# DLRM tower: embedding lookups, pairwise dot products, three-layer MLP

A Trainium2 kernel in raw Bass, and a series of changes to it. Each change is traced through the code, then its result is given.

The batch of 2048 is cut into eight chunks of 256, handled as four pairs. Tables of 1000 rows are kept on chip as a high and a low part and are looked up by one-hot matmuls into `oh_ps` (and, for the lookups in `EXTRA`, `mlp_ps`); the other tables, and in some pairs the last of the small ones, are gathered by indirect DMA in numbered units and transposed through `tr_ps` into `feat`. The tensor engine forms the pairwise products of a chunk, the scalar and vector engines copy them out, and the sync engine, joined by the scalar engine for half of the last chunk, passes them through `dots_dram` into the layout that the MLP reads. The tensor and scalar engines both walk the step strings in `ORDER`, while the vector engine makes the one-hot parts and runs the third layer. Counting semaphores such as `transposed`, `looked_up_out`, `dots_done`, `dots_stored` and `h2_made` order all engines and guard every reuse of a buffer.

## The inputs

The reference program's inputs, by name, type and shape:

~~~text
r_dense_features: float32 [2048, 128]
ids: int32 [2048, 26]
tbl_0: float32 [1000, 128]
tbl_1: float32 [1000, 128]
tbl_2: float32 [125000, 128]
tbl_3: float32 [1250, 128]
tbl_4: float32 [1000, 128]
tbl_5: float32 [12500, 128]
tbl_6: float32 [12500, 128]
tbl_7: float32 [12500, 128]
tbl_8: float32 [1000, 128]
tbl_9: float32 [1000, 128]
tbl_10: float32 [1000, 128]
tbl_11: float32 [12500, 128]
tbl_12: float32 [1000, 128]
tbl_13: float32 [1250, 128]
tbl_14: float32 [12500, 128]
tbl_15: float32 [12500, 128]
tbl_16: float32 [1000, 128]
tbl_17: float32 [1250, 128]
tbl_18: float32 [12500, 128]
tbl_19: float32 [1000, 128]
tbl_20: float32 [12500, 128]
tbl_21: float32 [1000, 128]
tbl_22: float32 [12500, 128]
tbl_23: float32 [1250, 128]
tbl_24: float32 [1000, 128]
tbl_25: float32 [1000, 128]
W_top1: float32 [607, 512]
b_top1: float32 [512]
W_top2: float32 [512, 256]
b_top2: float32 [256]
W_top3: float32 [256, 1]
~~~

## The kernel

This version passes the check below.

~~~python
import concourse.bass as bass
from concourse import mybir
from concourse.alu_op_type import AluOpType as ALU
from contextlib import ExitStack
import itertools
B, F, D = 2048, 26, 128
ROWS = [1000, 1000, 125000, 1250, 1000, 12500, 12500, 12500, 1000, 1000, 1000, 12500, 1000,
        1250, 12500, 12500, 1000, 1250, 12500, 1000, 12500, 1000, 12500, 1250, 1000, 1000]
N1, N2 = 512, 256
P = 128
NF = F + 1
SMALL = min(ROWS)
LOOKUPS = (12, 12, 11, 11)
NO = min(LOOKUPS)
ONEHOT = [f for f in range(F) if ROWS[f] == SMALL][:max(LOOKUPS)]
GATHERED = [f for f in range(F) if f not in ONEHOT]
CH = 256
TILES = CH // P
NCH = B // CH
BOTH = 2 * CH
NPAIR = NCH // 2
Q = 4
NI = NF
QS = CH // Q
PACK = 2
TILE = P // (Q // PACK)
ALONE = len(GATHERED) // 2
UNITS = 2 * ALONE + 1
UNIT = [GATHERED[2 * u:2 * u + 2] for u in range(ALONE)]
ODD = ONEHOT[NO]
RING = 6
RPP = 8
TP = SMALL // RPP
PARTS = 4
PROWS = RPP // PARTS
PLACES = 3
IDSLOTS = 6
RAWS = 8
GPU = 8
GUNITS = QS // GPU
NJ = NF - 1
PAIRS = NF * (NF - 1) // 2
DIST = NF // 2
ZC = -(-PAIRS // P)
ZR = PAIRS // ZC
ZI = ZR // DIST
LAYER2 = 4
EXTRA = (LOOKUPS[0] + 2, LOOKUPS[0] + 3)
HALF = RPP * D // 2
WARM = 24
FIRST = ("i0 a0 b0 i1 s1 l0 c0 i2 s2 l1 c1 i3 s3 r0 l2 c2 i4 s4 r1 l3 c3 i5 s5 r2 l4 c4 s6 i6 r3 l5 c5 s7 i7 r4 "
         "l6 c6 s8 i8 r5 l7 c7 s9 i9 r6 f l8 c8 s10 i10 l9 c9 s11 i11 r8 l10 c10 j0 l11 c11 r9 e0 e1 e2 e3 r10 j1 "
         "e4 e5 g j2 e6 e7 r11 j3 j4 j5")
SECOND = ("l0 q12 l1 q13 l2 l3 q14 d0 d1 d2 d3 d4 d5 d6 c0 d7 c1 c2 c3 r0 o0 o1 o2 r1 o3 r2 o4 i6 "
          "l4 c4 r3 i7 l5 c5 r4 i8 l6 c6 r5 l7 c7 i9 l8 c8 r6 i10 f l9 c9 i11 l10 c10 r8 l11 c11 r9 "
          "j0 m0 g m1 e0 e1 r10 e2 e3 e4 e5 e6 e7 r11 m2 j1 r12 m3 j2 j3 m4 r13 j4 j5")
LEAD = "l1 r0 o0 o1 r1 d0 d1 d2 d3 d4 d5 d6 c0 d7 c1 r2 o2 r3 o3 o4 r4 "
THIRD = ("l0 q14 " + LEAD + "l2 c2 l3 c3 r5 i6 l4 c4 r6 i7 l5 c5 i8 r7 f l6 c6 i9 l7 c7 r8 i10 l8 c8 r9 l9 c9 l10 c10 "
         "r10 j0 m0 g m1 r11 e0 e1 e2 e3 r12 e4 e5 e6 e7 r13 m2 j1 m3 r14 j2 j3 m4 j4 j5")
LAST = ("l0 " + LEAD + "l2 c2 l3 c3 r5 i6 l4 c4 r6 i7 l5 c5 i8 r7 f l6 c6 i9 l7 c7 r8 i10 l8 c8 r9 l9 c9 r10 g l10 c10 "
        "r11 m0 m1 r12 e0 e1 e2 e3 e4 e5 e6 e7")
TAIL = "k2 q13 k3 k4 q14 d0 d1 d2 d3 d4 d5 d6 d7 o0 o1 o2 o3 o4 m0 m1 m2 m3 m4"
ORDER = [FIRST, SECOND, THIRD, LAST, TAIL]
WEIGHT_DMAS = ZC + 6
DMA = 16
def steps(order):
    return [(step[0], int(step[1:] or 0)) for step in order.split()]
def looked(j):
    return sum(LOOKUPS[:j])
def has_odd(j):
    return LOOKUPS[j] == NO
def unit_no(j, u):
    return UNITS * j - sum(not has_odd(i) for i in range(j)) + u - (not has_odd(j) and u > ALONE)
def pair(row):
    i, d = divmod(row, DIST)
    if i == NF - 1:
        return NJ - DIST + d, NF - 1
    i, j = divmod(i * (NJ + 1) + d + 1, NJ)
    return min(i, j), max(i, j)
assert sorted(pair(row) for row in range(PAIRS)) == [(a, b) for a in range(NF) for b in range(a + 1, NF)]
Z_DMAS = ZC + 2
def dlrm_tower(nc, dense_t, dense_f, idx, ids_t, tables, w1, b1, w2, b2, w3, y):
    fp32, fp32r, i32, i16 = mybir.dt.float32, mybir.dt.float32r, mybir.dt.int32, mybir.dt.int16
    ACT = mybir.ActivationFunctionType
    dots_dram = nc.dram_tensor("dots_scratch", (2, NI * (NJ + 1), CH), fp32, kind="Internal").ap()
    ctx = ExitStack()
    with ctx:
        def sb(name, shape, dt):
            return ctx.enter_context(nc.sbuf_tensor(name, shape, dt))
        def ps(name, shape, dt):
            return ctx.enter_context(nc.psum_tensor(name, shape, dt))
        def sem(name):
            return ctx.enter_context(nc.semaphore(name))
        feat = sb("feat", [P, 2, CH, NF], fp32)
        table_hi = sb("table_hi", [P, NO + 1, RPP * D], fp32r)
        table_lo = sb("table_lo", [P, NO + 1, RPP * D], fp32r)
        onehot = sb("onehot", [P, PLACES, PROWS, BOTH], fp32r)
        ids_bc = sb("ids_bc", [P, IDSLOTS, BOTH], i16)
        rows = sb("rows", [P, RING, 2, TILES, D], fp32)
        dense_sb = sb("dense_sb", [P, CH], fp32)
        idx_sb = sb("idx_sb", [P, 2, UNITS * 2 * TILES], i32)
        dots = sb("dots", [P, PACK * NJ * QS], fp32)
        zt = sb("zt", [P, ZC + 1, CH], fp32)
        w1_sb = sb("w1_sb", [P, ZC + 1, N1], fp32)
        w2_sb = sb("w2_sb", [P, N1 // P, N2], fp32)
        w3_sb = sb("w3_sb", [P, N2], fp32)
        b1_sb = sb("b1_sb", [P, N1 // P], fp32)
        b2_sb = sb("b2_sb", [P, N2], fp32)
        h1 = sb("h1", [P, N1 // P, CH], fp32)
        h2 = sb("h2", [P, TILES, N2], fp32)
        y_sb = sb("y_sb", [P, B // P], fp32)
        row_i = sb("row_i", [P, 1], i32)
        row_f = sb("row_f", [P, 1], fp32)
        ident = sb("ident", [P, P], fp32)
        diag = h1[:, 2, 0:P].bitcast(i32)
        w1_dense2 = h1[:, 0:2, :].rearrange("p a b -> p (a b)")
        def raw_table(u):
            slot = u % RAWS
            if slot < 3:
                return dots[:, slot * RPP * D:(slot + 1) * RPP * D]
            if slot == 3:
                return zt[:].rearrange("p c b -> p (c b)")
            if slot == 4:
                return h1[:].rearrange("p c b -> p (c b)")
            if slot == 7:
                return w2_sb[:].rearrange("p c n -> p (c n)")
            return w1_sb[:, 2 * (slot - 5):2 * (slot - 4), :].rearrange("p c n -> p (c n)")
        tr_ps = ps("tr_ps", [P, 2, 2, CH], fp32)
        oh_ps = ps("oh_ps", [P, 2, BOTH], fp32)
        dot_ps = ps("dot_ps", [P, 2, 512], fp32)
        mlp_ps = ps("mlp_ps", [P, 2, 512], fp32)
        idx_loaded = [sem(f"idx_loaded{p}") for p in range(2)]
        ids_loaded = [sem(f"ids_loaded{s}") for s in range(IDSLOTS)]
        rows_loaded = [sem(f"rows_loaded{s}") for s in range(RING)]
        dense_loaded = sem("dense_loaded")
        table_loaded = [sem(f"table_loaded{u}") for u in range(NO + 1)]
        dense_out = sem("dense_out")
        weights_loaded = sem("weights_loaded")
        iotas_made = sem("iotas_made")
        ids_shifted = sem("ids_shifted")
        row_f_made = sem("row_f_made")
        ident_made = sem("ident_made")
        warmed = sem("warmed")
        half_loaded = sem("half_loaded")
        half_hi_made = sem("half_hi_made")
        half_lo_made = sem("half_lo_made")
        hi_made = sem("hi_made")
        lo_made = sem("lo_made")
        w1_summed = sem("w1_summed")
        onehot_made = sem("onehot_made")
        onehot_read = sem("onehot_read")
        transposed = sem("transposed")
        transposed_out = sem("transposed_out")
        looked_up_out = sem("looked_up_out")
        dots_done = sem("dots_done")
        dots_out_act = sem("dots_out_act")
        dots_out_dve = sem("dots_out_dve")
        dots_stored = sem("dots_stored")
        last_stored = sem("last_stored")
        z_loaded = [sem(f"z_loaded{p}") for p in range(2)]
        l1_done = sem("l1_done")
        h1_made = sem("h1_made")
        l2_done = sem("l2_done")
        h2_made = sem("h2_made")
        y_made = sem("y_made")
        y_stored = sem("y_stored")
        def onehot_part(m, part):
            return onehot[0:TP, (PARTS * m + part) % PLACES]
        def lookup_out(m):
            if m in EXTRA:
                return mlp_ps[:, EXTRA.index(m), :]
            return oh_ps[:, m % 2, :]
        def feat_view(par, fs):
            v = feat[:, par].rearrange("p b f -> p f b")
            return v[:, fs[0] + 1:fs[-1] + 2:max(fs[-1] - fs[0], 1)]
        def unit_view(u):
            if u == ALONE:
                return feat[:, :, :, ODD + 1]
            return feat_view(int(u > ALONE), UNIT[u % (ALONE + 1)])
        def spare(a, b):
            return feat[:, 0].rearrange("p b f -> p (b f)")[:, a:b]
        def z_of(n):
            if n >= NCH - 2:
                z = n - (NCH - 2)
                return spare(z * (ZC + 1) * CH, (z + 1) * (ZC + 1) * CH).rearrange("p (c b) -> p c b", b=CH)
            return zt[:]
        def dots_of(n):
            if n == NCH - 1:
                return spare(2 * (ZC + 1) * CH, 2 * (ZC + 1) * CH + PACK * NJ * QS)
            return dots[:]
        def dot_rows(t):
            return slice(TILE * t, TILE * t + PACK * NI)
        def dot_copy(n, v, t):
            dst = dots_of(n)[dot_rows(t)].rearrange("p (x g) -> p x g", g=QS)[:, :, v * GPU:(v + 1) * GPU]
            src = dot_ps[dot_rows(t), v % 2, 0:GPU * PACK * NJ].rearrange("p (g x) -> p x g", g=GPU)
            return dst, src
        def store_quarter(engine, n, q):
            products = dots_dram[n % 2, 0:NI * NJ, :].rearrange("(i j) b -> i j b", j=NJ)
            row = TILE * (q // PACK) + NI * (q % PACK)
            own = dots_of(n)[row:row + NI].rearrange("p (k j g) -> p k j g", k=PACK, j=NJ)
            engine.dma_start(products[:, :, q * QS:(q + 1) * QS], own[:, q % PACK]
                             ).then_inc(last_stored if n == NCH - 1 else dots_stored, DMA)
        block = ctx.enter_context(nc.Block())
        @block.sync
        def _(sp):
            def load_idx(j):
                if j >= 2:
                    sp.wait_ge(transposed, unit_no(j - 1, 0))
                sp.dma_start(idx_sb[:, j % 2, :], idx[j]).then_inc(idx_loaded[j % 2], DMA)
            def load_ids(m):
                if m >= IDSLOTS:
                    sp.wait_ge(onehot_made, PARTS * (m - IDSLOTS + 1))
                sp.dma_start(ids_bc[:, m % IDSLOTS, :], ids_t[m]).then_inc(ids_loaded[m % IDSLOTS], DMA)
            def load_dense(n):
                if n:
                    sp.wait_ge(dense_out, n)
                sp.dma_start(dense_sb[:], dense_f[n]).then_inc(dense_loaded, DMA)
            def load_first_table():
                raw = raw_table(0)
                src = tables[ONEHOT[0]].rearrange("(r c) d -> r (c d)", c=RPP)
                for half in range(2):
                    cs = slice(half * HALF, (half + 1) * HALF)
                    loaded = table_loaded[0] if half else half_loaded
                    sp.dma_start(raw[0:120, cs], src[0:120, cs]).then_inc(loaded, DMA)
                    sp.dma_start(raw[120:TP, cs], src[120:TP, cs]).then_inc(loaded, DMA)
            def load_table(u):
                raw = raw_table(u)
                src = tables[ONEHOT[u]].rearrange("(r c) d -> r (c d)", c=RPP)
                if u >= RAWS:
                    sp.wait_ge(lo_made, u - RAWS + 1)
                if u == 4:
                    sp.wait_ge(ident_made, 1)
                sp.dma_start(raw[0:120], src[0:120]).then_inc(table_loaded[u], DMA)
                sp.dma_start(raw[120:TP], src[120:TP]).then_inc(table_loaded[u], DMA)
            def store_products(n):
                sp.wait_ge(dots_out_act, GUNITS * (n + 1))
                sp.wait_ge(dots_out_dve, GUNITS * (n + 1))
                for q in range(Q if n < NCH - 1 else Q // 2):
                    store_quarter(sp, n, q)
            def make_z(n):
                z = z_of(n)
                loaded = z_loaded[n % 2]
                if 0 < n < NCH - 2:
                    sp.wait_ge(l1_done, N1 // P * n)
                sp.dma_start(z[:, ZC, :], dense_t[n]).then_inc(loaded, DMA)
                if n == NCH - 1:
                    sp.wait_ge(last_stored, Q * DMA)
                else:
                    sp.wait_ge(dots_stored, Q * DMA * (n + 1))
                for c in range(ZC):
                    i0, m = c * ZI, min(ZI, NF - 1 - c * ZI)
                    runs = dots_dram[n % 2, i0 * (NJ + 1) + 1:(i0 + m) * (NJ + 1) + 1, :]
                    sp.dma_start(z[0:m * DIST, c, :],
                                 runs.rearrange("(i d) b -> i d b", d=NJ + 1)[:, 0:DIST, :]
                                 ).then_inc(loaded, DMA)
                sp.dma_start(z[ZR - DIST:ZR, ZC - 1, :], dots_dram[n % 2, NI * NJ - DIST:NI * NJ, :]
                             ).then_inc(loaded, DMA)
            load_idx(0)
            load_first_table()
            for u in range(1, IDSLOTS):
                load_ids(u)
                load_table(u)
            for u in range(IDSLOTS, RAWS):
                load_table(u)
            load_dense(0)
            load_idx(1)
            for u in range(RAWS, NO + 1):
                load_table(u)
                load_ids(u - RAWS + IDSLOTS)
            for u in range(NO + 1 - RAWS + IDSLOTS, NO + 1):
                load_ids(u)
            load_dense(1)
            for u in range(3):
                load_ids(looked(1) + u)
            sp.wait_ge(lo_made, RAWS)
            for c in range(ZC):
                sp.dma_start(w1_sb[0:ZR, c, :], w1[D + c * ZR:D + (c + 1) * ZR, :]).then_inc(weights_loaded, DMA)
            sp.dma_start(w1_sb[:, ZC, :], w1[0:D, :]).then_inc(weights_loaded, DMA)
            sp.dma_start(w1_dense2, w1[D + PAIRS:, :]).then_inc(weights_loaded, DMA)
            sp.dma_start(w2_sb[:], w2.rearrange("(c p) n -> p c n", p=P)).then_inc(weights_loaded, DMA)
            sp.dma_start(w3_sb[:], w3.broadcast_to([P, N2])).then_inc(weights_loaded, DMA)
            sp.dma_start(b1_sb[:], b1).then_inc(weights_loaded, DMA)
            sp.dma_start(b2_sb[:], b2.broadcast_to([P, N2])).then_inc(weights_loaded, DMA)
            for j in range(NPAIR):
                n = 2 * j
                if j:
                    store_products(n - 1)
                    for u in range(IDSLOTS, NO - 2):
                        load_ids(looked(j) + u)
                    make_z(n - 1)
                    for u in range(NO - 2, LOOKUPS[j]):
                        load_ids(looked(j) + u)
                    load_dense(n + 1)
                if j < NPAIR - 1:
                    for u in range(0 if j else 3, IDSLOTS):
                        load_ids(looked(j + 1) + u)
                store_products(n)
                make_z(n)
                if j < NPAIR - 1:
                    load_dense(n + 2)
                if j < NPAIR - 2:
                    load_idx(j + 2)
            store_products(NCH - 1)
            make_z(NCH - 1)
            sp.wait_ge(y_made, TILES * NCH)
            sp.dma_start(y, y_sb[:]).then_inc(y_stored, DMA)
            sp.wait_ge(y_stored, DMA)
        @block.gpsimd
        def _(pool):
            nc.gpsimd.iota(row_i[:], [[1, 1]], base=0, channel_multiplier=-RPP)
            nc.gpsimd.iota(diag, [[1, P]], base=0, channel_multiplier=-1).then_inc(iotas_made, 1)
            for j, u in itertools.product(range(NPAIR), range(UNITS)):
                if u == ALONE and not has_odd(j):
                    continue
                i = unit_no(j, u)
                if u == 0:
                    pool.wait_ge(idx_loaded[j % 2], DMA * (j // 2 + 1))
                if i >= RING:
                    pool.wait_ge(transposed, i - RING + 1)
                for k in range(2):
                    f = ODD if u == ALONE else UNIT[u % (ALONE + 1)][k]
                    for t in range(TILES):
                        x = (2 * u + k) * TILES + t
                        nc.gpsimd.indirect_dma_start(
                            rows[:, i % RING, k, t, :], None, tables[f],
                            bass.IndirectOffsetOnAxis(ap=idx_sb[:, j % 2, x:x + 1], axis=0),
                        ).then_inc(rows_loaded[i % RING], DMA)
        @block.scalar
        def _(act):
            def split_first_hi(half):
                cs = slice(half * HALF, (half + 1) * HALF)
                act.wait_ge(table_loaded[0] if half else half_loaded, 2 * DMA)
                nc.scalar.activation(table_hi[0:TP, 0, cs], raw_table(0)[0:TP, cs], ACT.Copy
                                     ).then_inc(hi_made if half else half_hi_made, 1)
            def split_hi(u):
                act.wait_ge(table_loaded[u], 2 * DMA)
                nc.scalar.activation(table_hi[0:TP, u, :], raw_table(u)[0:TP], ACT.Copy).then_inc(hi_made, 1)
            def shift_ids(m):
                act.wait_ge(ids_loaded[m % IDSLOTS], DMA * (m // IDSLOTS + 1))
                ids = ids_bc[:, m % IDSLOTS, :]
                nc.scalar.activation(ids, ids, ACT.Identity, bias=row_f[:, 0:1]).then_inc(ids_shifted, 1)
            def dense_to_feat(n):
                act.wait_ge(dense_loaded, DMA * (n + 1))
                nc.scalar.activation(feat_view(n % 2, [-1])[:, 0], dense_sb[:], ACT.Copy).then_inc(dense_out, 1)
            def transposed_to_feat(j, u):
                i = unit_no(j, u)
                act.wait_ge(transposed, i + 1)
                nc.scalar.activation(unit_view(u), tr_ps[:, i % 2], ACT.Copy).then_inc(transposed_out, 1)
            def looked_up_to_feat(j, u):
                m = looked(j) + u
                act.wait_ge(onehot_read, PARTS * (m + 1))
                if j:
                    act.wait_ge(dots_done, 2 * j * GUNITS)
                both = feat[:, :, :, ONEHOT[u] + 1]
                nc.scalar.activation(both, lookup_out(m).rearrange("p (c b) -> p c b", c=2), ACT.Copy
                                     ).then_inc(looked_up_out, 1)
            def dots_to_sbuf(n, v):
                act.wait_ge(dots_done, n * GUNITS + v + 1)
                if v == 0 and 0 < n < NCH - 1:
                    act.wait_ge(dots_stored, Q * DMA * n)
                nc.scalar.activation(*dot_copy(n, v, 0), ACT.Copy).then_inc(dots_out_act, 1)
            def relu1(n, x):
                if n == 0 and x == 0:
                    act.wait_ge(weights_loaded, WEIGHT_DMAS * DMA)
                    act.wait_ge(w1_summed, 1)
                act.wait_ge(l1_done, n * (N1 // P) + x + 1)
                nc.scalar.activation(h1[:, x, :], mlp_ps[:, x % 2, 0:CH], ACT.Relu,
                                     bias=b1_sb[:, x:x + 1]).then_inc(h1_made, 1)
            act.dma_start(ids_bc[:, 0, :], ids_t[0]).then_inc(ids_loaded[0], DMA)
            act.wait_ge(iotas_made, 1)
            nc.scalar.activation(row_f[:], row_i[:], ACT.Copy).then_inc(row_f_made, 1)
            act.wait_ge(row_f_made, 1)
            for j in range(NPAIR + 1):
                n = 2 * j
                for kind, x in steps(ORDER[j]):
                    if kind == "i":
                        shift_ids(looked(j) + x)
                    if kind == "j":
                        shift_ids(looked(j + 1) + x)
                    if kind in "ab":
                        split_first_hi("ab".index(kind))
                    if kind == "s":
                        split_hi(x)
                    if kind == "c":
                        looked_up_to_feat(j, x)
                    if kind == "r":
                        transposed_to_feat(j, x)
                    if kind == "q":
                        transposed_to_feat(j - 1, x)
                    if kind == "f":
                        dense_to_feat(n)
                    if kind == "g":
                        dense_to_feat(n + 1)
                    if kind == "d":
                        dots_to_sbuf(n - 1, x)
                    if kind == "e":
                        dots_to_sbuf(n, x)
                    if kind in "kom" and x < LAYER2:
                        relu1(n - 3 + "kom".index(kind), x)
                    if kind == "d" and n == NCH and x == GUNITS - 1:
                        act.wait_ge(dots_out_act, GUNITS * NCH)
                        act.wait_ge(dots_out_dve, GUNITS * NCH)
                        for q in range(Q // 2, Q):
                            store_quarter(act, NCH - 1, q)
        @block.vector
        def _(dve):
            dve.wait_ge(iotas_made, 1)
            nc.vector.tensor_scalar(ident[:], diag, 0.0, None, ALU.is_equal).then_inc(ident_made, 1)
            def split_first_lo(half):
                cs = slice(half * HALF, (half + 1) * HALF)
                dve.wait_ge(hi_made if half else half_hi_made, 1)
                nc.vector.tensor_tensor(table_lo[0:TP, 0, cs], raw_table(0)[0:TP, cs],
                                        table_hi[0:TP, 0, cs].bitcast(fp32), ALU.subtract
                                        ).then_inc(lo_made if half else half_lo_made, 1)
            def split_lo(u):
                dve.wait_ge(hi_made, u + 1)
                nc.vector.tensor_tensor(table_lo[0:TP, u, :], raw_table(u)[0:TP],
                                        table_hi[0:TP, u, :].bitcast(fp32), ALU.subtract).then_inc(lo_made, 1)
            def make_part(m, part):
                if part == 0:
                    dve.wait_ge(ids_shifted, m + 1)
                if PARTS * m + part >= PLACES:
                    dve.wait_ge(onehot_read, PARTS * m + part + 1 - PLACES)
                for c in range(PROWS):
                    last = nc.vector.tensor_scalar(onehot_part(m, part)[:, c, :], ids_bc[0:TP, m % IDSLOTS, :],
                                                   float(part * PROWS + c), None, ALU.is_equal)
                last.then_inc(onehot_made, 1)
            def dots_to_sbuf(n):
                for v in range(GUNITS):
                    dve.wait_ge(dots_done, n * GUNITS + v + 1)
                    if v == 0 and 0 < n < NCH - 1:
                        dve.wait_ge(dots_stored, Q * DMA * n)
                    nc.vector.tensor_copy(*dot_copy(n, v, 1)).then_inc(dots_out_dve, 1)
            def layer3(n):
                if n:
                    dve.wait_ge(y_made, n * TILES)
                for t in range(TILES):
                    dve.wait_ge(l2_done, n * TILES + t + 1)
                    nc.vector.tensor_tensor(h2[:, t, :], mlp_ps[:, t, 0:N2], b2_sb[:], ALU.add).then_inc(h2_made, 1)
                for t in range(TILES):
                    dve.wait_ge(h2_made, n * TILES + t + 1)
                    nc.vector.scalar_tensor_tensor(h2[:, t, :], h2[:, t, :], 0.0, w3_sb[:], ALU.max, ALU.mult,
                                                   accum_out=y_sb[:, n * TILES + t:n * TILES + t + 1]
                                                   ).then_inc(y_made, 1)
            make_part(0, 0)
            split_first_lo(0)
            make_part(0, 1)
            split_first_lo(1)
            make_part(0, 2)
            make_part(0, 3)
            for u in range(1, NO + 1):
                split_lo(u)
                for part in range(PARTS):
                    make_part(u, part)
            for j in range(NPAIR):
                n = 2 * j
                lead = PARTS * (4 if j == 1 else 2)
                if j:
                    for i in range(PLACES, lead + PLACES):
                        make_part(looked(j) + i // PARTS, i % PARTS)
                    dots_to_sbuf(n - 1)
                    layer3(n - 2)
                    for i in range(lead + PLACES, LOOKUPS[j] * PARTS):
                        make_part(looked(j) + i // PARTS, i % PARTS)
                if j < NPAIR - 1:
                    for i in range(PLACES):
                        make_part(looked(j + 1) + i // PARTS, i % PARTS)
                dots_to_sbuf(n)
                if j == 0:
                    dve.wait_ge(weights_loaded, WEIGHT_DMAS * DMA)
                    nc.vector.tensor_tensor(w1_sb[:, ZC, :], w1_sb[:, ZC, :], w1_dense2, ALU.add
                                            ).then_inc(w1_summed, 1)
                elif j < NPAIR - 1:
                    layer3(n - 1)
            layer3(NCH - 3)
            dots_to_sbuf(NCH - 1)
            for n in range(NCH - 2, NCH):
                layer3(n)
        @block.tensor
        def _(pe):
            def transposes(j, u):
                i = unit_no(j, u)
                pe.wait_ge(rows_loaded[i % RING], DMA * TILES * 2 * (i // RING + 1))
                if i == 0:
                    pe.wait_ge(ident_made, 1)
                if i >= 2:
                    pe.wait_ge(transposed_out, i - 1)
                for k in range(2):
                    for t in range(TILES):
                        last = nc.tensor.transpose(tr_ps[:, i % 2, k, t * P:(t + 1) * P], rows[:, i % RING, k, t, :],
                                                   ident[:])
                last.then_inc(transposed, 1)
            def lookup(j, u):
                m = looked(j) + u
                if m == 0:
                    pe.wait_ge(half_hi_made, 1)
                    pe.wait_ge(half_lo_made, 1)
                elif j == 0:
                    pe.wait_ge(hi_made, u + 1)
                    pe.wait_ge(lo_made, u + 1)
                if m in EXTRA:
                    pe.wait_ge(warmed, 1)
                elif m >= 2:
                    pe.wait_ge(looked_up_out, m - 1 - 2 * (m - 2 in EXTRA))
                for part in range(PARTS):
                    if m == 0 and part == PARTS // 2:
                        pe.wait_ge(hi_made, 1)
                        pe.wait_ge(lo_made, 1)
                    pe.wait_ge(onehot_made, PARTS * m + part + 1)
                    for table in (table_hi, table_lo):
                        for c in range(PROWS):
                            row = part * PROWS + c
                            last = nc.tensor.matmul(lookup_out(m), table[0:TP, u, row * D:(row + 1) * D],
                                                    onehot_part(m, part)[:, c, :],
                                                    start=(table is table_hi and row == 0),
                                                    stop=(table is table_lo and row == RPP - 1))
                    last.then_inc(onehot_read, 1)
            def dot_products(n, v):
                if v == 0:
                    pe.wait_ge(transposed_out, unit_no(n // 2, UNITS if n % 2 else ALONE + has_odd(n // 2)))
                    pe.wait_ge(looked_up_out, looked(n // 2 + 1))
                    pe.wait_ge(dense_out, n + 1)
                if n or v >= 2:
                    pe.wait_ge(dots_out_act, n * GUNITS + v - 1)
                    pe.wait_ge(dots_out_dve, n * GUNITS + v - 1)
                for gi in range(GPU):
                    for t in range(Q // PACK):
                        b0 = Q * (v * GPU + gi) + PACK * t
                        batches = feat[:, n % 2, b0:b0 + PACK, :]
                        last = nc.tensor.matmul(dot_ps[dot_rows(t), v % 2, gi * PACK * NJ:(gi + 1) * PACK * NJ],
                                                batches.rearrange("p q f -> p (q f)"),
                                                batches[:, :, 0:NJ],
                                                start=True, stop=True)
                last.then_inc(dots_done, 1)
            def layer1(n, x):
                if x == 0:
                    pe.wait_ge(z_loaded[n % 2], DMA * Z_DMAS * (n // 2 + 1))
                    if n == 0:
                        pe.wait_ge(weights_loaded, WEIGHT_DMAS * DMA)
                        pe.wait_ge(w1_summed, 1)
                        pe.wait_ge(looked_up_out, EXTRA[-1] + 1)
                if x < 2 and n:
                    pe.wait_ge(h2_made, n * TILES - 1 + x)
                if x >= 2:
                    pe.wait_ge(h1_made, n * (N1 // P) + x - 1)
                for c in range(ZC + 1):
                    m = ZR if c < ZC else P
                    last = nc.tensor.matmul(mlp_ps[:, x % 2, 0:CH], w1_sb[0:m, c, x * P:(x + 1) * P],
                                            z_of(n)[0:m, c, :], start=(c == 0), stop=(c == ZC))
                last.then_inc(l1_done, 1)
            def layer2(n):
                for t in range(TILES):
                    for c in range(N1 // P):
                        if t == 0 and c in (0, N1 // P - 1):
                            pe.wait_ge(h1_made, (N1 // P) * (n + 1) - (c == 0))
                        last = nc.tensor.matmul(mlp_ps[:, t, 0:N2], h1[:, c, t * P:(t + 1) * P],
                                                w2_sb[:, c, :], start=(c == 0), stop=(c == N1 // P - 1))
                    last.then_inc(l2_done, 1)
            pe.wait_ge(ident_made, 1)
            for i in range(WARM):
                last = nc.tensor.transpose(mlp_ps[:, i % 2, 0:P], ident[:], ident[:])
            last.then_inc(warmed, 1)
            for j in range(NPAIR + 1):
                n = 2 * j
                for kind, x in steps(ORDER[j]):
                    if kind == "l":
                        lookup(j, x)
                    if kind == "r":
                        transposes(j, x)
                    if kind == "q":
                        transposes(j - 1, x)
                    if kind == "d":
                        dot_products(n - 1, x)
                    if kind == "e":
                        dot_products(n, x)
                    if kind in "kom" and x < LAYER2:
                        layer1(n - 3 + "kom".index(kind), x)
                    if kind in "kom" and x == LAYER2:
                        layer2(n - 3 + "kom".index(kind))
def kernel(**inputs):
    import numpy as np
    import concourse.bacc as bacc
    from concourse.bass_utils import run_bass_kernel_spmd
    nc = bacc.Bacc("TRN2", target_bir_lowering=False, num_devices=1, dynamic_dma_scratch_size=4096)
    ids = np.ascontiguousarray(inputs["ids"])
    dense = np.asarray(inputs["r_dense_features"])
    ids16 = ids.view(np.int16).reshape(B, F, -1)[:, :, 0]
    def grouped(a):
        return a.reshape(Q, QS, -1).transpose(1, 0, 2).reshape(CH, -1)
    def rows_of(n, fs):
        return grouped(ids[n * CH:(n + 1) * CH, fs]).reshape(TILES, P, -1).transpose(1, 2, 0).reshape(P, -1)
    idx = np.stack([np.concatenate([rows_of(n, GATHERED), rows_of(n, [ODD]), rows_of(n + 1, [ODD]),
                                    rows_of(n + 1, GATHERED)], 1) for n in range(0, NCH, 2)])
    looked_up = np.concatenate([np.concatenate([grouped(ids16[n * CH:(n + 1) * CH, ONEHOT[:LOOKUPS[n // 2]]]).T
                                                for n in (2 * j, 2 * j + 1)], 1) for j in range(NPAIR)])
    looked_up = np.repeat(looked_up[:, None], P, 1)
    place = {ab: row for row, ab in enumerate((a, b) for a in range(NF) for b in range(a + 1, NF))}
    order = np.r_[0:D, [D + place[pair(row)] for row in range(PAIRS)], D + PAIRS:2 * D + PAIRS]
    arrays = {
        "dense_t": dense.reshape(NCH, CH, D).transpose(0, 2, 1),
        "dense_f": np.stack([grouped(dense[n * CH:(n + 1) * CH]).T for n in range(NCH)]),
        "idx": idx,
        "ids_t": looked_up,
    }
    for f in range(F):
        arrays[f"tbl_{f}"] = inputs[f"tbl_{f}"]
    arrays["W_top1"], arrays["W_top2"] = np.asarray(inputs["W_top1"])[order], inputs["W_top2"]
    arrays["b_top1"] = np.asarray(inputs["b_top1"]).reshape(-1, P).T
    for name in ("b_top2", "W_top3"):
        arrays[name] = np.asarray(inputs[name]).reshape(1, N2)
    arrays = {name: np.ascontiguousarray(a) for name, a in arrays.items()}
    aps = {name: nc.dram_tensor(name + "_dram", a.shape, mybir.dt.from_np(a.dtype), kind="ExternalInput").ap()
           for name, a in arrays.items()}
    y = nc.dram_tensor("y_dram", (P, B // P), mybir.dt.float32, kind="ExternalOutput").ap()
    dlrm_tower(nc, aps["dense_t"], aps["dense_f"], aps["idx"], aps["ids_t"], [aps[f"tbl_{f}"] for f in range(F)],
               aps["W_top1"], aps["b_top1"], aps["W_top2"], aps["b_top2"], aps["W_top3"], y)
    r = run_bass_kernel_spmd(nc, [{name + "_dram": a for name, a in arrays.items()}], core_ids=[0])
    return r.results[0]["y_dram"].T.reshape(B, 1)
~~~

## The check

Each version is built for the chip and then run in the instruction-level simulator with its race detector on. The run must end, and the outputs must be finite and agree with the reference within bounds. A version can fail by a data race (a PSUM bank conflict among them), a semaphore race, a deadlock, NaN or inf, wrong values, a read of memory that it has not written, or a refusal by the build. The simulator fills memory that was never written with NaN and refuses most reads of bytes that still belong to an earlier tile.

## Change 1, to the kernel above

~~~diff
--- before.py
+++ after.py
@@ -10,7 +10,7 @@
 P = 128
 NF = F + 1
 SMALL = min(ROWS)
-LOOKUPS = (12, 12, 11, 11)
+LOOKUPS = (12, 11, 11, 11)
 NO = min(LOOKUPS)
 ONEHOT = [f for f in range(F) if ROWS[f] == SMALL][:max(LOOKUPS)]
 GATHERED = [f for f in range(F) if f not in ONEHOT]
@@ -45,20 +45,20 @@
 ZR = PAIRS // ZC
 ZI = ZR // DIST
 LAYER2 = 4
-EXTRA = (LOOKUPS[0] + 2, LOOKUPS[0] + 3)
+EXTRA = LOOKUPS[0] + 2
 HALF = RPP * D // 2
 WARM = 24
 FIRST = ("i0 a0 b0 i1 s1 l0 c0 i2 s2 l1 c1 i3 s3 r0 l2 c2 i4 s4 r1 l3 c3 i5 s5 r2 l4 c4 s6 i6 r3 l5 c5 s7 i7 r4 "
-         "l6 c6 s8 i8 r5 l7 c7 s9 i9 r6 f l8 c8 s10 i10 l9 c9 s11 i11 r8 l10 c10 j0 l11 c11 r9 e0 e1 e2 e3 r10 j1 "
+         "l6 c6 s8 i8 r5 l7 c7 s9 i9 r6 f l8 c8 s10 i10 l9 c9 s11 i11 r8 l10 c10 r9 j0 l11 c11 e0 e1 e2 e3 r10 j1 "
          "e4 e5 g j2 e6 e7 r11 j3 j4 j5")
-SECOND = ("l0 q12 l1 q13 l2 l3 q14 d0 d1 d2 d3 d4 d5 d6 c0 d7 c1 c2 c3 r0 o0 o1 o2 r1 o3 r2 o4 i6 "
-          "l4 c4 r3 i7 l5 c5 r4 i8 l6 c6 r5 l7 c7 i9 l8 c8 r6 i10 f l9 c9 i11 l10 c10 r8 l11 c11 r9 "
-          "j0 m0 g m1 e0 e1 r10 e2 e3 e4 e5 e6 e7 r11 m2 j1 r12 m3 j2 j3 m4 r13 j4 j5")
-LEAD = "l1 r0 o0 o1 r1 d0 d1 d2 d3 d4 d5 d6 c0 d7 c1 r2 o2 r3 o3 o4 r4 "
-THIRD = ("l0 q14 " + LEAD + "l2 c2 l3 c3 r5 i6 l4 c4 r6 i7 l5 c5 i8 r7 f l6 c6 i9 l7 c7 r8 i10 l8 c8 r9 l9 c9 l10 c10 "
-         "r10 j0 m0 g m1 r11 e0 e1 e2 e3 r12 e4 e5 e6 e7 r13 m2 j1 m3 r14 j2 j3 m4 j4 j5")
-LAST = ("l0 " + LEAD + "l2 c2 l3 c3 r5 i6 l4 c4 r6 i7 l5 c5 i8 r7 f l6 c6 i9 l7 c7 r8 i10 l8 c8 r9 l9 c9 r10 g l10 c10 "
-        "r11 m0 m1 r12 e0 e1 e2 e3 e4 e5 e6 e7")
+SECOND = ("l0 q12 l1 q13 l2 q14 d0 d1 d2 d3 d4 d5 d6 c0 d7 c1 c2 r0 o0 o1 o2 r1 o3 r2 o4 "
+          "r3 i6 l3 c3 r4 i7 l4 c4 r5 i8 l5 c5 i9 l6 c6 r6 i10 l7 c7 r7 f l8 c8 r8 l9 c9 r9 l10 c10 r10 "
+          "j0 m0 g m1 e0 e1 r11 e2 e3 e4 e5 e6 e7 r12 m2 j1 m3 r13 j2 j3 m4 r14 j4 j5")
+LEAD = "l0 l1 r0 o0 o1 r1 d0 d1 d2 d3 d4 d5 d6 c0 d7 c1 r2 o2 r3 o3 o4 r4 "
+THIRD = (LEAD + "l2 c2 l3 c3 r5 i6 l4 c4 r6 i7 l5 c5 i8 r7 f l6 c6 i9 l7 c7 r8 i10 l8 c8 r9 l9 c9 l10 c10 r10 "
+         "j0 m0 g m1 r11 e0 e1 e2 e3 r12 e4 e5 e6 e7 r13 m2 j1 m3 r14 j2 j3 m4 j4 j5")
+LAST = (LEAD + "l2 c2 l3 c3 r5 i6 l4 c4 r6 i7 l5 c5 i8 r7 f l6 c6 i9 l7 c7 r8 i10 l8 c8 r9 l9 c9 r10 g l10 c10 r11 "
+        "m0 m1 r12 e0 e1 e2 e3 e4 e5 e6 e7")
 TAIL = "k2 q13 k3 k4 q14 d0 d1 d2 d3 d4 d5 d6 d7 o0 o1 o2 o3 o4 m0 m1 m2 m3 m4"
 ORDER = [FIRST, SECOND, THIRD, LAST, TAIL]
 WEIGHT_DMAS = ZC + 6
@@ -67,10 +67,8 @@
     return [(step[0], int(step[1:] or 0)) for step in order.split()]
 def looked(j):
     return sum(LOOKUPS[:j])
-def has_odd(j):
-    return LOOKUPS[j] == NO
 def unit_no(j, u):
-    return UNITS * j - sum(not has_odd(i) for i in range(j)) + u - (not has_odd(j) and u > ALONE)
+    return UNITS * j - (j > 0) + u - (j == 0 and u > ALONE)
 def pair(row):
     i, d = divmod(row, DIST)
     if i == NF - 1:
@@ -167,9 +165,9 @@
         def onehot_part(m, part):
             return onehot[0:TP, (PARTS * m + part) % PLACES]
         def lookup_out(m):
-            if m in EXTRA:
-                return mlp_ps[:, EXTRA.index(m), :]
-            return oh_ps[:, m % 2, :]
+            if m == EXTRA:
+                return mlp_ps[:, 0, :]
+            return oh_ps[:, (m - (m > EXTRA)) % 2, :]
         def feat_view(par, fs):
             v = feat[:, par].rearrange("p b f -> p f b")
             return v[:, fs[0] + 1:fs[-1] + 2:max(fs[-1] - fs[0], 1)]
@@ -288,7 +286,7 @@
                     for u in range(IDSLOTS, NO - 2):
                         load_ids(looked(j) + u)
                     make_z(n - 1)
-                    for u in range(NO - 2, LOOKUPS[j]):
+                    for u in range(NO - 2, NO):
                         load_ids(looked(j) + u)
                     load_dense(n + 1)
                 if j < NPAIR - 1:
@@ -310,7 +308,7 @@
             nc.gpsimd.iota(row_i[:], [[1, 1]], base=0, channel_multiplier=-RPP)
             nc.gpsimd.iota(diag, [[1, P]], base=0, channel_multiplier=-1).then_inc(iotas_made, 1)
             for j, u in itertools.product(range(NPAIR), range(UNITS)):
-                if u == ALONE and not has_odd(j):
+                if j == 0 and u == ALONE:
                     continue
                 i = unit_no(j, u)
                 if u == 0:
@@ -454,13 +452,13 @@
                     make_part(u, part)
             for j in range(NPAIR):
                 n = 2 * j
-                lead = PARTS * (4 if j == 1 else 2)
+                lead = PARTS * (3 if j == 1 else 2)
                 if j:
                     for i in range(PLACES, lead + PLACES):
                         make_part(looked(j) + i // PARTS, i % PARTS)
                     dots_to_sbuf(n - 1)
                     layer3(n - 2)
-                    for i in range(lead + PLACES, LOOKUPS[j] * PARTS):
+                    for i in range(lead + PLACES, NO * PARTS):
                         make_part(looked(j) + i // PARTS, i % PARTS)
                 if j < NPAIR - 1:
                     for i in range(PLACES):
@@ -472,9 +470,8 @@
                                             ).then_inc(w1_summed, 1)
                 elif j < NPAIR - 1:
                     layer3(n - 1)
-            layer3(NCH - 3)
             dots_to_sbuf(NCH - 1)
-            for n in range(NCH - 2, NCH):
+            for n in range(NCH - 3, NCH):
                 layer3(n)
         @block.tensor
         def _(pe):
@@ -498,10 +495,10 @@
                 elif j == 0:
                     pe.wait_ge(hi_made, u + 1)
                     pe.wait_ge(lo_made, u + 1)
-                if m in EXTRA:
+                if m == EXTRA:
                     pe.wait_ge(warmed, 1)
                 elif m >= 2:
-                    pe.wait_ge(looked_up_out, m - 1 - 2 * (m - 2 in EXTRA))
+                    pe.wait_ge(looked_up_out, m - 1 - (m in (EXTRA + 1, EXTRA + 2)))
                 for part in range(PARTS):
                     if m == 0 and part == PARTS // 2:
                         pe.wait_ge(hi_made, 1)
@@ -517,7 +514,7 @@
                     last.then_inc(onehot_read, 1)
             def dot_products(n, v):
                 if v == 0:
-                    pe.wait_ge(transposed_out, unit_no(n // 2, UNITS if n % 2 else ALONE + has_odd(n // 2)))
+                    pe.wait_ge(transposed_out, unit_no(n // 2, UNITS if n % 2 else ALONE + (n > 0)))
                     pe.wait_ge(looked_up_out, looked(n // 2 + 1))
                     pe.wait_ge(dense_out, n + 1)
                 if n or v >= 2:
@@ -538,7 +535,7 @@
                     if n == 0:
                         pe.wait_ge(weights_loaded, WEIGHT_DMAS * DMA)
                         pe.wait_ge(w1_summed, 1)
-                        pe.wait_ge(looked_up_out, EXTRA[-1] + 1)
+                        pe.wait_ge(looked_up_out, EXTRA + 1)
                 if x < 2 and n:
                     pe.wait_ge(h2_made, n * TILES - 1 + x)
                 if x >= 2:
~~~

The change cuts the second pair to eleven lookups, keeps one lookup (`EXTRA`) in `mlp_ps`, rewrites the step orders and moves `layer3(NCH - 3)` behind `dots_to_sbuf(NCH - 1)`. Two things are to be checked: whether each `looked_up_out` wait in `lookup` covers the copy of the previous lookup in its `oh_ps` bank, and whether the `h2_made` waits in `layer1` are reached without a circular wait.

`looked(1)` is 12, so `EXTRA` = 14 is the second pair's third lookup, sent to `mlp_ps[:, 0, :]`. `lookup_out` places lookups 12, 13, 15 and 16 in `oh_ps` banks 0, 1, 0 and 1; from 17 on, lookup m follows m - 2. The `c` steps ascend, so a `looked_up_out` count of k covers copies 0 to k - 1. Lookups 15 and 16 await 13 and 14, which covers copies 12 and 13; the others in `oh_ps`, from lookup 2 on, await m - 1, which covers m - 2. `layer1(0, 0)` awaits 15, so copy 14 has left `mlp_ps`.

In `TAIL`, `o0` and `o1` are `layer1(6, 0)` and `layer1(6, 1)`. They await `h2_made` 11 and 12, the additions of `layer3(5)`, which now follow `dots_to_sbuf(7)`. That copy awaits `dots_done` 57 to 64, and `layer3(5)` awaits `l2_done` 11 and 12. The tensor engine issues `k4`, which is `layer2(5)`, and `d0` to `d7` ahead of `o0`, and the copies that `d0` to `d7` await need nothing from `o0`. `layer3(6)` then serves `m0` and `m1` after `o4`, so the chain has no cycle.

Verdict: it passes the check.

Result: the version passed the check.

## Change 2, on top of change 1

~~~diff
--- before.py
+++ after.py
@@ -58,8 +58,8 @@
 THIRD = (LEAD + "l2 c2 l3 c3 r5 i6 l4 c4 r6 i7 l5 c5 i8 r7 f l6 c6 i9 l7 c7 r8 i10 l8 c8 r9 l9 c9 l10 c10 r10 "
          "j0 m0 g m1 r11 e0 e1 e2 e3 r12 e4 e5 e6 e7 r13 m2 j1 m3 r14 j2 j3 m4 j4 j5")
 LAST = (LEAD + "l2 c2 l3 c3 r5 i6 l4 c4 r6 i7 l5 c5 i8 r7 f l6 c6 i9 l7 c7 r8 i10 l8 c8 r9 l9 c9 r10 g l10 c10 r11 "
-        "m0 m1 r12 e0 e1 e2 e3 e4 e5 e6 e7")
-TAIL = "k2 q13 k3 k4 q14 d0 d1 d2 d3 d4 d5 d6 d7 o0 o1 o2 o3 o4 m0 m1 m2 m3 m4"
+        "m0 m1 r12 e0 e1 e2 e3 r13 e4 e5 e6 e7 r14")
+TAIL = "k2 k3 k4 d0 d1 d2 d3 d4 d5 d6 d7 o0 o1 o2 o3 o4 m0 m1 m2 m3 m4"
 ORDER = [FIRST, SECOND, THIRD, LAST, TAIL]
 WEIGHT_DMAS = ZC + 6
 DMA = 16
@@ -154,7 +154,6 @@
         dots_out_act = sem("dots_out_act")
         dots_out_dve = sem("dots_out_dve")
         dots_stored = sem("dots_stored")
-        last_stored = sem("last_stored")
         z_loaded = [sem(f"z_loaded{p}") for p in range(2)]
         l1_done = sem("l1_done")
         h1_made = sem("h1_made")
@@ -192,12 +191,6 @@
             dst = dots_of(n)[dot_rows(t)].rearrange("p (x g) -> p x g", g=QS)[:, :, v * GPU:(v + 1) * GPU]
             src = dot_ps[dot_rows(t), v % 2, 0:GPU * PACK * NJ].rearrange("p (g x) -> p x g", g=GPU)
             return dst, src
-        def store_quarter(engine, n, q):
-            products = dots_dram[n % 2, 0:NI * NJ, :].rearrange("(i j) b -> i j b", j=NJ)
-            row = TILE * (q // PACK) + NI * (q % PACK)
-            own = dots_of(n)[row:row + NI].rearrange("p (k j g) -> p k j g", k=PACK, j=NJ)
-            engine.dma_start(products[:, :, q * QS:(q + 1) * QS], own[:, q % PACK]
-                             ).then_inc(last_stored if n == NCH - 1 else dots_stored, DMA)
         block = ctx.enter_context(nc.Block())
         @block.sync
         def _(sp):
@@ -233,18 +226,18 @@
             def store_products(n):
                 sp.wait_ge(dots_out_act, GUNITS * (n + 1))
                 sp.wait_ge(dots_out_dve, GUNITS * (n + 1))
-                for q in range(Q if n < NCH - 1 else Q // 2):
-                    store_quarter(sp, n, q)
+                products = dots_dram[n % 2, 0:NI * NJ, :].rearrange("(i j) b -> i j b", j=NJ)
+                for q in range(Q):
+                    row = TILE * (q // PACK) + NI * (q % PACK)
+                    own = dots_of(n)[row:row + NI].rearrange("p (k j g) -> p k j g", k=PACK, j=NJ)
+                    sp.dma_start(products[:, :, q * QS:(q + 1) * QS], own[:, q % PACK]).then_inc(dots_stored, DMA)
             def make_z(n):
                 z = z_of(n)
                 loaded = z_loaded[n % 2]
                 if 0 < n < NCH - 2:
                     sp.wait_ge(l1_done, N1 // P * n)
                 sp.dma_start(z[:, ZC, :], dense_t[n]).then_inc(loaded, DMA)
-                if n == NCH - 1:
-                    sp.wait_ge(last_stored, Q * DMA)
-                else:
-                    sp.wait_ge(dots_stored, Q * DMA * (n + 1))
+                sp.wait_ge(dots_stored, Q * DMA * (n + 1))
                 for c in range(ZC):
                     i0, m = c * ZI, min(ZI, NF - 1 - c * ZI)
                     runs = dots_dram[n % 2, i0 * (NJ + 1) + 1:(i0 + m) * (NJ + 1) + 1, :]
@@ -395,11 +388,6 @@
                         dots_to_sbuf(n, x)
                     if kind in "kom" and x < LAYER2:
                         relu1(n - 3 + "kom".index(kind), x)
-                    if kind == "d" and n == NCH and x == GUNITS - 1:
-                        act.wait_ge(dots_out_act, GUNITS * NCH)
-                        act.wait_ge(dots_out_dve, GUNITS * NCH)
-                        for q in range(Q // 2, Q):
-                            store_quarter(act, NCH - 1, q)
         @block.vector
         def _(dve):
             dve.wait_ge(iotas_made, 1)
~~~

The change moves the last pair's units 13 and 14 from `TAIL` into `LAST`, and has the sync engine store all quarters of the last chunk, counted on `dots_stored` in place of `last_stored`. Two things are to be checked: whether each `dots_stored` wait in `make_z` counts only stores up to its own chunk, and whether units 13 and 14 overwrite `feat` only after its earlier readers finish.

Each chunk has `Q` = 4 stores of 16, and `make_z(n)` awaits 64(n + 1) on `dots_stored`. Every store now comes from the sync engine, whose program runs `store_products(n)` before `make_z(n)` and `store_products(n + 1)` after it. While the wait for n stands, exactly 4(n + 1) stores have been issued, and their full sum is the awaited count: 448 for chunk 6, 512 for chunk 7. A later chunk's store cannot stand in for a missing one.

Units 13 and 14 of the last pair write `feat[:, 1]`, last read by `dot_products(5, v)`, the steps `d0` to `d7` near the front of `LAST`. `r13` stands after `e3` and `r14` after `e7`. By then the scalar engine has passed `dots_to_sbuf(5, 7)`, which awaits `dots_done` 48, an increment on the last of those matmuls. The Trainium skill's TensorE page states that matmuls complete in program order, so 48 covers every read. `dot_products(7, 0)` awaits `transposed_out` 59, so units 57 and 58 are in `feat` before chunk 7 is read.

Verdict: it passes the check.

Result: the version passed the check.

## Change 3, on top of change 2

~~~diff
--- before.py
+++ after.py
@@ -154,6 +154,7 @@
         dots_out_act = sem("dots_out_act")
         dots_out_dve = sem("dots_out_dve")
         dots_stored = sem("dots_stored")
+        last_stored = sem("last_stored")
         z_loaded = [sem(f"z_loaded{p}") for p in range(2)]
         l1_done = sem("l1_done")
         h1_made = sem("h1_made")
@@ -191,6 +192,12 @@
             dst = dots_of(n)[dot_rows(t)].rearrange("p (x g) -> p x g", g=QS)[:, :, v * GPU:(v + 1) * GPU]
             src = dot_ps[dot_rows(t), v % 2, 0:GPU * PACK * NJ].rearrange("p (g x) -> p x g", g=GPU)
             return dst, src
+        def store_quarter(engine, n, q):
+            products = dots_dram[n % 2, 0:NI * NJ, :].rearrange("(i j) b -> i j b", j=NJ)
+            row = TILE * (q // PACK) + NI * (q % PACK)
+            own = dots_of(n)[row:row + NI].rearrange("p (k j g) -> p k j g", k=PACK, j=NJ)
+            engine.dma_start(products[:, :, q * QS:(q + 1) * QS], own[:, q % PACK]
+                             ).then_inc(last_stored if n == NCH - 1 else dots_stored, DMA)
         block = ctx.enter_context(nc.Block())
         @block.sync
         def _(sp):
@@ -247,8 +254,7 @@
                 sp.dma_start(z[ZR - DIST:ZR, ZC - 1, :], dots_dram[n % 2, NI * NJ - DIST:NI * NJ, :]
                              ).then_inc(loaded, DMA)
             load_idx(0)
-            load_first_table()
-            for u in range(1, IDSLOTS):
+            for u in range(IDSLOTS):
                 load_ids(u)
                 load_table(u)
             for u in range(IDSLOTS, RAWS):
@@ -388,6 +394,11 @@
                         dots_to_sbuf(n, x)
                     if kind in "kom" and x < LAYER2:
                         relu1(n - 3 + "kom".index(kind), x)
+                    if kind == "d" and n == NCH and x == GUNITS - 1:
+                        act.wait_ge(dots_out_act, GUNITS * NCH)
+                        act.wait_ge(dots_out_dve, GUNITS * NCH)
+                        for q in range(Q // 2, Q):
+                            store_quarter(act, NCH - 1, q)
         @block.vector
         def _(dve):
             dve.wait_ge(iotas_made, 1)
~~~

The change restores `store_quarter`, `last_stored` and the scalar engine's stores of the last chunk, and replaces `load_first_table()` by `load_ids(0)` and `load_table(0)` in the sync engine's loop. Two things are to be checked: whether `half_loaded` reaches the count that `split_first_hi(0)` awaits, and whether `make_z(NCH - 1)` reads `dots_dram` only after every store to it has landed.

`split_first_hi(0)` awaits `half_loaded` 32. The increments of `half_loaded` stand in `load_first_table`, whose call is removed, so the scalar engine would park at `a0`. In the last chunk, the sync engine's loop stores all four quarters and `make_z(NCH - 1)` awaits 512 on `dots_stored`; the scalar engine stores quarters 2 and 3 again, counted on `last_stored`, which that wait does not cover. Both places are faulty, but a third is met earlier.

The scalar engine still begins with `act.dma_start(ids_bc[:, 0, :], ids_t[0])`. The sync engine's second transfer is now `load_ids(0)`, which writes the same slot and skips its wait because 0 is below `IDSLOTS`. The Trainium skill's DMA page says that only a completion wait orders two transfers, and these two, on different queues, have none between them. Both add 16 to `ids_loaded[0]`, while `shift_ids(0)` awaits only 16, so the second transfer can overwrite ids already shifted in place. These writes stand near the front of both programs, and `i0` precedes `a0`, so this data race on `ids_bc` comes before the deadlock.

Verdict: it fails with a data race.

Result: the version failed with a data race.

~~~text
RaceCondition: Single-core race (core 0)
WRITE(ids_bc) without proper synchronization with prior op WRITE(ids_bc) that updates ids_loaded0 to 16, but this WRITE only waited on ids_loaded0 >= 0. Both are SDMA packets (numbered per (queue, engine) ring, over the whole run, in the order their producers registered them): prior is packets on HWDGE queue of Activation (qActDynamicHW) engines 0,1,2,3,4,5,6,7,8,9,10,11,12,13,14,15 (#0 on engine 0); current is packets on HWDGE queue of SP (qSPDynamicHW) engines 0,1,2,3,4,5,6,7,8,9,10,11,12,13,14,15 (#1 on engine 0): different DMA queues, and nothing but a waited semaphore orders packets acros [cut]
[cut]
~~~

## Change 4, to the kernel above

~~~diff
--- before.py
+++ after.py
@@ -10,7 +10,7 @@
 P = 128
 NF = F + 1
 SMALL = min(ROWS)
-LOOKUPS = (12, 12, 11, 11)
+LOOKUPS = (12, 11, 11, 11)
 NO = min(LOOKUPS)
 ONEHOT = [f for f in range(F) if ROWS[f] == SMALL][:max(LOOKUPS)]
 GATHERED = [f for f in range(F) if f not in ONEHOT]
@@ -52,14 +52,15 @@
          "l6 c6 s8 i8 r5 l7 c7 s9 i9 r6 f l8 c8 s10 i10 l9 c9 s11 i11 r8 l10 c10 j0 l11 c11 r9 e0 e1 e2 e3 r10 j1 "
          "e4 e5 g j2 e6 e7 r11 j3 j4 j5")
 SECOND = ("l0 q12 l1 q13 l2 l3 q14 d0 d1 d2 d3 d4 d5 d6 c0 d7 c1 c2 c3 r0 o0 o1 o2 r1 o3 r2 o4 i6 "
-          "l4 c4 r3 i7 l5 c5 r4 i8 l6 c6 r5 l7 c7 i9 l8 c8 r6 i10 f l9 c9 i11 l10 c10 r8 l11 c11 r9 "
-          "j0 m0 g m1 e0 e1 r10 e2 e3 e4 e5 e6 e7 r11 m2 j1 r12 m3 j2 j3 m4 r13 j4 j5")
-LEAD = "l1 r0 o0 o1 r1 d0 d1 d2 d3 d4 d5 d6 c0 d7 c1 r2 o2 r3 o3 o4 r4 "
-THIRD = ("l0 q14 " + LEAD + "l2 c2 l3 c3 r5 i6 l4 c4 r6 i7 l5 c5 i8 r7 f l6 c6 i9 l7 c7 r8 i10 l8 c8 r9 l9 c9 l10 c10 "
-         "r10 j0 m0 g m1 r11 e0 e1 e2 e3 r12 e4 e5 e6 e7 r13 m2 j1 m3 r14 j2 j3 m4 j4 j5")
-LAST = ("l0 " + LEAD + "l2 c2 l3 c3 r5 i6 l4 c4 r6 i7 l5 c5 i8 r7 f l6 c6 i9 l7 c7 r8 i10 l8 c8 r9 l9 c9 r10 g l10 c10 "
-        "r11 m0 m1 r12 e0 e1 e2 e3 e4 e5 e6 e7")
-TAIL = "k2 q13 k3 k4 q14 d0 d1 d2 d3 d4 d5 d6 d7 o0 o1 o2 o3 o4 m0 m1 m2 m3 m4"
+          "l4 c4 r3 i7 l5 c5 r4 i8 l6 c6 r5 l7 c7 i9 l8 c8 r6 i10 f l9 c9 r7 l10 c10 r8 "
+          "j0 m0 g m1 e0 e1 e2 e3 r9 e4 e5 e6 e7 r10 m2 j1 m3 j2 r11 m4 j3 r12 j4 j5")
+THIRD = ("l0 l1 q13 o0 o1 q14 d0 d1 d2 d3 d4 d5 d6 c0 d7 c1 r0 o2 o3 r1 o4 r2 "
+         "l2 c2 r3 i6 l3 c3 i7 l4 c4 r4 i8 l5 c5 r5 l6 c6 i9 r6 l7 c7 i10 f l8 c8 r7 l9 c9 r8 l10 c10 r9 "
+         "j0 m0 g m1 e0 e1 r10 e2 e3 e4 e5 e6 e7 r11 m2 j1 r12 m3 j2 j3 m4 r13 j4 j5")
+LAST = ("l0 l1 q14 o0 o1 r0 d0 d1 d2 d3 d4 d5 d6 c0 d7 c1 r1 o2 o3 r2 o4 r3 "
+        "l2 c2 l3 c3 r4 i6 l4 c4 r5 i7 l5 c5 i8 r6 l6 c6 i9 r7 f l7 c7 i10 l8 c8 r8 l9 c9 r9 g l10 c10 r10 "
+        "m0 m1 e0 e1 e2 e3 r11 e4 e5 e6 e7 r12")
+TAIL = "k2 k3 q13 k4 q14 d0 d1 d2 d3 d4 d5 d6 d7 o0 o1 o2 o3 o4 m0 m1 m2 m3 m4"
 ORDER = [FIRST, SECOND, THIRD, LAST, TAIL]
 WEIGHT_DMAS = ZC + 6
 DMA = 16
@@ -151,6 +152,7 @@
         onehot_read = sem("onehot_read")
         transposed = sem("transposed")
         transposed_out = sem("transposed_out")
+        shared_out = sem("shared_out")
         looked_up_out = sem("looked_up_out")
         dots_done = sem("dots_done")
         dots_out_act = sem("dots_out_act")
~~~

The change gives the second pair eleven lookups, so that its odd unit is gathered, rewrites the step orders from `SECOND` to `TAIL`, and declares an unused semaphore `shared_out`. Two things are to be checked: whether `ORDER` runs every unit once, in `unit_no` order and before the dot products that read it, and whether the `transposed` wait in `load_idx` is met without a circular wait.

`has_odd(1)` is now true, so `unit_no` gives the pairs 0 to 13, 14 to 28, 29 to 43 and 44 to 58. `FIRST` runs `r0` to `r11` without `r7`, and `SECOND` opens with `q12`, `q13`, `q14`: 0 to 13. `SECOND` goes on with `r0` to `r12` and `THIRD` takes `q13`, `q14`; `THIRD` runs `r0` to `r13` and `LAST` takes `q14`; `LAST` runs `r0` to `r12` and `TAIL` takes `q13`, `q14`. Chunks 2, 4 and 6 await `transposed_out` 22, 37 and 52, and `r7` (21, 36, 51) stands before `e0`. Odd chunks await 14, 29, 44 and 59, with `q14` before `d0`.

`load_idx(2)` awaits `transposed` 14, given by `q14` in `SECOND`. The lookups ahead of it, 12 to 15, use ids loaded earlier by the sync engine. `load_idx(3)` awaits 29, given by `q14` in `THIRD`. Ahead of that stand lookups 23 and 24, whose ids are loaded, and `o0` and `o1`, which need `make_z(2)`, issued before `load_idx(3)`. Their gathers use `load_idx(0)` and `load_idx(1)`, so no circle forms.

Verdict: it passes the check.

Result: the version passed the check.

## Change 5, on top of change 4

~~~diff
--- before.py
+++ after.py
@@ -62,6 +62,7 @@
         "m0 m1 e0 e1 e2 e3 r11 e4 e5 e6 e7 r12")
 TAIL = "k2 k3 q13 k4 q14 d0 d1 d2 d3 d4 d5 d6 d7 o0 o1 o2 o3 o4 m0 m1 m2 m3 m4"
 ORDER = [FIRST, SECOND, THIRD, LAST, TAIL]
+SHARED = [(0, UNITS - 1), (NPAIR - 1, UNITS - 1)]
 WEIGHT_DMAS = ZC + 6
 DMA = 16
 def steps(order):
@@ -347,7 +348,8 @@
             def transposed_to_feat(j, u):
                 i = unit_no(j, u)
                 act.wait_ge(transposed, i + 1)
-                nc.scalar.activation(unit_view(u), tr_ps[:, i % 2], ACT.Copy).then_inc(transposed_out, 1)
+                ks = slice(0, 1 if (j, u) in SHARED else 2)
+                nc.scalar.activation(unit_view(u)[:, ks], tr_ps[:, i % 2, ks], ACT.Copy).then_inc(transposed_out, 1)
             def looked_up_to_feat(j, u):
                 m = looked(j) + u
                 act.wait_ge(onehot_read, PARTS * (m + 1))
@@ -427,6 +429,10 @@
                     last = nc.vector.tensor_scalar(onehot_part(m, part)[:, c, :], ids_bc[0:TP, m % IDSLOTS, :],
                                                    float(part * PROWS + c), None, ALU.is_equal)
                 last.then_inc(onehot_made, 1)
+            def shared_to_feat(j, u):
+                i = unit_no(j, u)
+                dve.wait_ge(transposed, i + 1)
+                nc.vector.tensor_copy(unit_view(u)[:, 1], tr_ps[:, i % 2, 1]).then_inc(shared_out, 1)
             def dots_to_sbuf(n):
                 for v in range(GUNITS):
                     dve.wait_ge(dots_done, n * GUNITS + v + 1)
@@ -460,6 +466,8 @@
                 if j:
                     for i in range(PLACES, lead + PLACES):
                         make_part(looked(j) + i // PARTS, i % PARTS)
+                    if j == 1:
+                        shared_to_feat(*SHARED[0])
                     dots_to_sbuf(n - 1)
                     layer3(n - 2)
                     for i in range(lead + PLACES, LOOKUPS[j] * PARTS):
@@ -475,6 +483,7 @@
                 elif j < NPAIR - 1:
                     layer3(n - 1)
             layer3(NCH - 3)
+            shared_to_feat(*SHARED[1])
             dots_to_sbuf(NCH - 1)
             for n in range(NCH - 2, NCH):
                 layer3(n)
@@ -487,6 +496,8 @@
                     pe.wait_ge(ident_made, 1)
                 if i >= 2:
                     pe.wait_ge(transposed_out, i - 1)
+                if i - 2 == unit_no(*SHARED[0]):
+                    pe.wait_ge(shared_out, 1)
                 for k in range(2):
                     for t in range(TILES):
                         last = nc.tensor.transpose(tr_ps[:, i % 2, k, t * P:(t + 1) * P], rows[:, i % RING, k, t, :],
@@ -520,6 +531,8 @@
             def dot_products(n, v):
                 if v == 0:
                     pe.wait_ge(transposed_out, unit_no(n // 2, UNITS if n % 2 else ALONE + has_odd(n // 2)))
+                    if (n // 2, UNITS - 1) in SHARED and n % 2:
+                        pe.wait_ge(shared_out, SHARED.index((n // 2, UNITS - 1)) + 1)
                     pe.wait_ge(looked_up_out, looked(n // 2 + 1))
                     pe.wait_ge(dense_out, n + 1)
                 if n or v >= 2:
~~~

The change splits the copy of unit `UNITS - 1` in the first and last pairs: the scalar engine copies its first half, and the vector engine its second, counted on `shared_out`. Two things are to be checked: whether `transposed_to_feat` and `shared_to_feat` may read one `tr_ps` bank with no order between them, and whether the `shared_out` waits cover every later use of the second half.

`tr_ps` is `[P, 2, 2, CH]` in fp32, so one value of `i % 2` spans 2 × 256 × 4 = 2048 bytes, a whole PSUM bank on 128 partitions. `unit_no(0, UNITS - 1)` is 13, so both halves of that unit lie in the second bank. At `q14` in `SECOND` the scalar engine awaits `transposed` 14 and reads `tr_ps[:, i % 2, ks]`. The vector engine's `shared_to_feat(*SHARED[0])` awaits the same 14 and reads `tr_ps[:, i % 2, 1]`. One increment by the tensor engine releases both, and neither awaits the other's `transposed_out` or `shared_out`. The Trainium skill's PSUM page forbids two engines in one bank and quadrant at once, two reads of different bytes included, because the hardware does not arbitrate. The two copies can therefore collide.

Unit 15 next writes this bank, and its transposes await `transposed_out` 14 and `shared_out` 1. `dot_products(1, 0)` awaits `shared_out` 1 and `dot_products(7, 0)` awaits 2; unit 58 is the last to be transposed. These waits cover every later use, but they hold back the tensor engine, so the two reads of unit 13 stay unordered.

Verdict: it fails with a data race.

Result: the version failed with a data race.

~~~text
PsumBankConflict: PSUM bank conflict (core 0): Activation READ(tr_ps) and the earlier DVE READ(tr_ps) both use PSUM bank 1, partitions 0-31, and nothing orders them: the earlier instruction is DVE instruction #158 and engine Activation is only synchronized with DVE instructions through #151. Two engines may not access one 2048-byte PSUM bank within the same 32-partition quadrant at the same time, reads included and whether or not their bytes overlap (here partitions 0-127 on DVE and 0-127 on Activation): the bank is one single-ported RAM per partition and the hardware does not arbitrate. On trn2 the NEFF runs to completion and NRT reports TRAINIUM_NC_ERROR_TYPE_PSUM_COLLISION (NRT_EXEC_COMPLETED_WITH_ERR, code 1004), a colliding read can return corrupted data and a colliding Activation or DVE write is mostly dropped; measured for every pairing of a PE write, an Activation read or write and a DVE read or write in one block, clean across quadrants and across banks. Order the two with a semaphore wait, or put them on different banks. (neuron-cc's scheduler fences such pairs, in a pass concourse does not run; Tile serializes the accesses to each PSUM bank.)
[cut]
~~~
